# A change to a kernel

A Trainium2 kernel in raw Bass. Each change is traced through the code before it is run; then its result is given, and at the end why.

## The inputs

The reference program's inputs, by name, type and shape:

~~~text
L0_attn_hidden_states: float32 [1, 1024, 512]
L0_attn_Wq_a: float32 [512, 192]
L0_attn_q_a_ln_w: float32 [192]
L0_attn_Wq_b: float32 [192, 6144]
L0_attn_Wkv_a: float32 [512, 128]
L0_attn_kv_a_ln_w: float32 [64]
L0_attn_Wkv_b: float32 [64, 8192]
L0_attn_Wo: float32 [4096, 512]
L0_ffn_gate_w: float32 [1792, 512]
L0_ffn_gate_su: float32 [1792, 4]
L0_ffn_gate_sv: float32 [4, 512]
L0_ffn_up_w: float32 [1792, 512]
L0_ffn_up_su: float32 [1792, 4]
L0_ffn_up_sv: float32 [4, 512]
L0_ffn_down_w: float32 [512, 1792]
L0_ffn_down_su: float32 [512, 4]
L0_ffn_down_sv: float32 [4, 1792]
L1_attn_attn_qkvw: float32 [512, 1536]
L1_attn_attn_qkvb: float32 [1536]
L1_attn_attn_ow: float32 [512, 512]
L1_attn_attn_ob: float32 [512]
L1_ffn_qweight: int32 [512, 512]
L1_ffn_scales: float32 [8192, 1]
L1_ffn_zeros: float32 [8192, 1]
L1_ffn_bias: float32 [512]
~~~

## The kernel

This version passes the check below. Parts that the changes do not touch are left out, as marked.

~~~python
import concourse.bass as bass
from concourse import mybir
from contextlib import ExitStack
F32 = mybir.dt.float32
F32R = mybir.dt.float32r
BF16 = mybir.dt.bfloat16
I32 = mybir.dt.int32
ALU = mybir.AluOpType
ACT = mybir.ActivationFunctionType
AX = mybir.AxisListType
P = 128
S = 1024
D = 512
NT = S // P
ND = D // P
BANK = 512
NHALF = S // BANK
LN_EPS = 1e-5
H = 32
QR, CR = 192, 64
NOPE, ROPE, VD = 128, 64, 128
PAIRS = H // 2
RMS_EPS = 1e-6
MLA_SCALE = float((NOPE + ROPE) ** -0.5)
PACK = 2 * (2 * P + CR + CR + D)
# ... lines 26 to 30 left out
HD = 16
GROUPS = H // 4
MHA_SCALE = float(HD ** -0.5)
QGROUP = 32
def wait(engine, semaphore, value):
    if isinstance(value, int) and value <= 0:
        return
    engine.wait_ge(semaphore, value)
class Semaphores:
    def __init__(self, nc, name):
        self.nc, self.name, self.taken = nc, name, []
# ... lines 42 to 47 left out
def norm_block(nc, name, x, hT, ident, project=None, out_dram=None, x_dram=None, scalar_work=None, vector_work=None,
               sync_work=None, projected=None, sync_first=None, sync_each=None, pool_work=None, following=None, begun=None):
    with ExitStack() as ctx:
        sem = lambda n: ctx.enter_context(nc.semaphore(f"{name}_{n}"))
        sb = lambda n, s, d=F32: ctx.enter_context(nc.sbuf_tensor(f"{name}_{n}", s, d))
# ... lines 53 to 55 left out
        if hT is not None:
            h_ready, ht_ready, ht_used = sem("h_ready"), sem("ht_ready"), sem("ht_used")
# ... lines 58 to 62 left out
        if begun is not None:
            x_tiles, x_in = ((0, NT),), [begun["x_in"]]
        elif x_dram is not None:
            x_tiles = ((0, NT),) if project is not None else ((0, 1), (1, NT))
            x_in = [sem(f"x_in{n}") for n in range(len(x_tiles))]
        py = begun["py"] if begun is not None else [
            ctx.enter_context(nc.psum_tensor(f"{name}_py{i}", [P, D], F32)) for i in range(2)]
        pt = [ctx.enter_context(nc.psum_tensor(f"{name}_pt{i}", [P, ND, P], F32)) for i in range(2)]
# ... lines 71 to 77 stand in the diff
        if x_dram is not None:
            @block.sync
            def _(sp):
                for n, (first, end) in enumerate(x_tiles):
                    sp.dma_start(x[:, first:end, :], x_dram[first * P:end * P, :].rearrange("(t p) d -> p t d", p=P)
                                 ).then_inc(x_in[n], 16)
# ... lines 84 to 212 left out
                sp.wait_ge(x_out, 16 * NT)
        if pool_work is not None:
# ... lines 215 to 221 stand in the diff
        NCH = H * ROPE // BANK
        HPC = BANK // ROPE
        NROT = NT * NCH
        BATCH = 2
        NB = NT // BATCH
        HN = 4
# ... lines 228 to 234 left out
        hn = sb("hn", [P, HN, D])
        stats, mv = sb("stats", [P, NT, 6]), sb("mv", [P, NT, 2])
        ln_std, ln_rstd, ln_eps = sb("ln_std", [P, NT]), sb("ln_rstd", [P, NT]), sb("ln_eps", [P, 1])
        squares = sb("squares", [P, 2, QR + CR])
        ssq, std, rstd = sb("ssq", [P, 2, NT]), sb("std", [P, 2, NT]), sb("rstd", [P, 2, NT])
        q_eps, k_eps = sb("q_eps", [P, 1]), sb("k_eps", [P, 1])
        rope_k = sb("rope_k", [P, NT, 2, ROPE])
# ... lines 242 to 248 stand in the diff
        pq, turned = ps[0:4], [ps[i][:].rearrange("p (k n) -> p k n", k=4) for i in range(6, 8)]
        x_in = [sem(f"x_in{n}") for n in range(1 + NT // 2)]
        ident_in, w_a_in, tables_in, scales_in, w_pe_in, rest_in = (sem(s) for s in (
            "ident_in", "w_a_in", "tables_in", "scales_in", "w_pe_in", "rest_in"))
        var_ready, ln_std_ready, h_ready, ht_ready, ht_used = (sem(s) for s in (
# ... lines 254 to 258 left out
        pe_ready, pt_ready, pt_used = sem("pe_ready"), sem("pt_ready"), sem("pt_used")
        pe_stored = [sem(f"pe_stored{i}") for i in range(2)]
# ... lines 261 to 263 left out
        half = QR - P
        @block.sync
        def _(sp):
            rows = io["x"].rearrange("(t p) d -> p t d", p=P)
            sp.dma_start(x[:, 0:1, :], rows[:, 0:1, :]).then_inc(x_in[0], 16)
            sp.dma_start(ident[:], io["ident"]).then_inc(ident_in, 16)
            sp.dma_start(x[:, 1:2, :], rows[:, 1:2, :]).then_inc(x_in[1], 16)
            sp.dma_start(w_a[:], io["w_a"]).then_inc(w_a_in, 16)
            for t in range(2, NT, 2):
# ... lines 273 to 291 stand in the diff
                pe.wait_ge(h_ready, t + 1)
                wait(pe, ht_used, t - 1)
                for k in range(ND):
                    last = nc.tensor.transpose(pt[t % 2][:, k, :], hn[:, t % HN, k * P:(k + 1) * P], ident[:])
# ... lines 296 to 303 left out
            def turn_parts(b):
                pe.wait_ge(tok_ready, b + 1)
                wait(pe, parts_ready, b)
                for n in range(BATCH):
                    t = b * BATCH + n
                    of = lambda kind: slice((2 * (kind % 2) + n) * P, (2 * (kind % 2) + n + 1) * P)
# ... lines 310 to 314 left out
            def rotary(n):
# ... lines 316 to 323 left out
                tokens, cols = tile_of(t), slice(c * BANK, (c + 1) * BANK)
# ... lines 325 to 330 left out
            def turn_pe(n):
                pe.wait_ge(pe_ready, n + 1)
                wait(pe, pt_used, n - 1)
                for a in range(4):
                    last = nc.tensor.transpose(turned[n % 2][:, a, :], q_pe[:, n % 4, a * P:(a + 1) * P], ident[:])
                last.then_inc(pt_ready, 1)
# ... lines 337 to 345 left out
            for n in range(NROT):
                rotary(n)
                if n == 2:
# ... lines 349 to 356 stand in the diff
                act.wait_ge(var_ready, t + 1)
                nc.scalar.activation(ln_std[:, t:t + 1], mv[:, t, 1:2], ACT.Sqrt, bias=ln_eps[:, 0:1]).then_inc(ln_std_ready, 1)
            def take_h(t):
                act.wait_ge(ht_ready, t + 1)
                nc.scalar.copy(hT[:, :, tile_of(t)], pt[t % 2]).then_inc(ht_used, 1)
# ... lines 362 to 369 left out
            def roots(b):
# ... lines 371 to 374 left out
                nc.scalar.activation(std[:, 1, now], ssq[:, 1, now], ACT.Sqrt, scale=1.0 / CR, bias=k_eps[:, 0:1]
                                     ).then_inc(std_ready, 1)
            def upper(b):
                tt = tokens_of(b)
# ... lines 379 to 388 stand in the diff
                    act.wait_ge(w_pe_in, 48)
                a, cut = n // (WCUT // 2), H * ROPE // (WCUT // 2)
                cols = slice(n % (WCUT // 2) * cut, (n % (WCUT // 2) + 1) * cut)
                nc.scalar.copy(w_pe_hi[:, a, cols], w_pe[:, a, cols]).then_inc(w_hi_ready, 1)
            def take_pe(n):
# ... lines 394 to 400 stand in the diff
                ln_root(t)
# ... lines 402 to 416 left out
            upper(NB - 2)
# ... lines 418 to 423 stand in the diff
            def then(instruction):
# ... lines 425 to 427 left out
            def moments(t):
                if t < 2 or t % 2 == 0:
                    dve.wait_ge(x_in[t if t < 2 else 1 + t // 2], 16)
# ... lines 431 to 438 left out
            def norm_parts(b):
# ... lines 440 to 452 left out
                for t in range(b * BATCH, (b + 1) * BATCH):
                    latent = raw[:, t, QR:QR + CR].unsqueeze(1).to_broadcast([P, 2, CR])
                    outer = ck[:, t, :].rearrange("p (a c) -> p a c", c=CR)[:, 0:3:2, :]
                    nc.vector.tensor_scalar(outer, latent, rstd[:, 1, t:t + 1], None, ALU.mult)
                    last = nc.vector.tensor_scalar(qn[:, t, :], raw[:, t, 0:QR], rstd[:, 0, t:t + 1], None, ALU.mult)
                last.then_inc(tok_ready, 1)
            def lower(b):
# ... lines 460 to 469 stand in the diff
                c, t = divmod(n, NT)
                dve.wait_ge(pq_ready, n + 1)
                wait(dve, pe_ready, n - 1)
# ... lines 473 to 495 left out
            rotate(1)
# ... lines 497 to 502 stand in the diff
            pool.wait_ge(pool_done, 1)
            for n in range(WCUT):
                a, cut = n // (WCUT // 2), H * ROPE // (WCUT // 2)
                rows = slice(0, P if a == 0 else half)
                cols = slice(n % (WCUT // 2) * cut, (n % (WCUT // 2) + 1) * cut)
                pool.wait_ge(w_hi_ready, n + 1)
# ... lines 509 to 514 stand in the diff
                by_two = lambda ap: ap.rearrange("p (i two) -> p i two", two=2)
                for two in range(2):
# ... lines 517 to 551 stand in the diff
        mix_ready, mix_taken, mixed_out = sem("mix_ready"), sem("mix_taken"), sem("mixed_out")
        block = ctx.enter_context(nc.Block())
        SLOTS = 2 * NT
        LAST = PAIRS - 1
# ... lines 556 to 580 left out
        def _(sp):
            def load_weights(i):
                if i:
                    sp.wait_ge(prep_ready, output_no(i - 1) + 1)
                sp.dma_start(w[:], io["w_pairs"][i * P:(i + 1) * P, :]).then_inc(w_in, 16)
            def load_rotary(i):
                wait(sp, pe_lo_ready, 4 * i)
                sp.dma_start(pe32[:], pe_scratch[i]).then_inc(pe_in, 16)
            def spread_rows(i, half):
                n = 2 * i + half
                sp.wait_ge(prep_used, row_no(i, half) + 1)
                sp.dma_start(r_scratch[i, half], row_inverse[:, half, :]).then_inc(row_out, 16)
                sp.wait_ge(row_out, 16 * (n + 1))
                wait(sp, mix_taken, n)
                for e in range(2):
                    row = r_scratch[i, half, 4 * e:4 * e + 4, :].rearrange("t q -> (t q)").unsqueeze(0)
                    sp.dma_start(spread[e * CR:(e + 1) * CR, :], row.to_broadcast([CR, BANK])).then_inc(spread_in, 16)
            def store(i, half):
# ... lines 599 to 606 stand in the diff
            load_rotary(2)
            spread_rows(0, 0)
            load_weights(3)
            for i in range(1, PAIRS):
# ... lines 611 to 630 left out
        def _(pe):
            def prep_absorb(i):
                pe.wait_ge(w_in, 16 * (i + 1))
                wait(pe, prep_used, absorb_no(i))
                for e in range(2):
                    nc.tensor.matmul(prep_ps[:, e * CR:(e + 1) * CR], w_q[:, e, 0:P], w_k[:, e, :], start=True, stop=True)
                    last = nc.tensor.matmul(prep_ps[:, P + e * CR:P + (e + 1) * CR], w_q[:, e, P:2 * P], w_k[:, e, :],
                                            start=True, stop=True)
                last.then_inc(prep_ready, 1)
            def prep_output(i):
                pe.wait_ge(prep_used, output_no(i))
                for e in range(2):
                    last = nc.tensor.matmul(prep_ps[e * CR:(e + 1) * CR, :], w_v[:, e, :], w_o[:, e, :], start=True, stop=True)
                last.then_inc(prep_ready, 1)
            def prep_queries(i, half):
                pe.wait_ge(prep_used, queries_no(i, half))
                h = half_of(half)
                for n, (weights, ranks) in enumerate((
                        (absorbed_hi[:, 0, :], m["q1_hi"][:, h]), (absorbed_hi[:, 0, :], m["q1_lo"][:, h]),
                        (absorbed_lo[:, 0, :], m["q1_hi"][:, h]), (absorbed_hi[:, 1, :], m["q2"][:, h]),
                        (absorbed_lo[:, 1, :], m["q2"][:, h]))):
                    last = nc.tensor.matmul(prep_ps[:], weights, ranks, start=n == 0, stop=n == 4)
                last.then_inc(prep_ready, 1)
# ... lines 654 to 666 left out
                    nc.tensor.matmul(out, q_hi[:, i % 2, e, q], m["kt_hi"][e][:, k], start=True, stop=False)
                    nc.tensor.matmul(out, q_hi[:, i % 2, e, q], m["kt_lo"][e][:, k], start=False, stop=False)
                    last = nc.tensor.matmul(out, q_lo[:, i % 2, e, q], m["kt_hi"][e][:, k], start=False, stop=True)
# ... lines 670 to 689 left out
                        last = nc.tensor.matmul(mix_ps[e * CR:(e + 1) * CR, j * P:BANK], m["ck"][:, j, 0:CR],
                                                low_turned[:, j, e, j * P:BANK], start=j == 0, stop=j == 3)
                last.then_inc(mix_ready, 1)
            def mix_high(i, first, end):
# ... lines 694 to 697 left out
                for j in range(first, end):
                    q0 = max(j - 4, 0) * P
                    for e in range(2):
                        last = nc.tensor.matmul(mix_ps[e * CR:(e + 1) * CR, q0:BANK], m["ck"][:, j, 0:CR],
# ... lines 702 to 713 stand in the diff
                for s in range(SLOTS):
                    for ahead in range(3):
                        if i + ahead < PAIRS:
# ... lines 717 to 740 left out
        def _(act):
            def take_absorbed(i):
                act.wait_ge(prep_ready, absorb_no(i) + 1)
                nc.scalar.copy(absorbed_hi[:].rearrange("p a n -> p (a n)"), prep_ps[:, 0:2 * P]).then_inc(absorbed_ready, 1)
            def take_output(i):
                act.wait_ge(prep_ready, output_no(i) + 1)
                nc.scalar.mul(w_hi[:, i, :], prep_ps[:], m["kw2"][:, 0:1]).then_inc(w_out_ready, 1)
            def take_queries(i, half):
                act.wait_ge(prep_ready, queries_no(i, half) + 1)
                for e in range(2):
                    rows = rows_of(e)[0]
                    last = nc.scalar.copy(q_hi[rows, i % 2, e, half_of(half)], prep_ps[rows, :])
                last.then_inc(q_hi_ready, 1)
            def take_rotary(i, e):
                act.wait_ge(pe_in, 16 * (i + 1))
                rows = rows_of(e)[1]
                nc.scalar.copy(q_hi[rows, i % 2, e, :], pe32[rows, :]).then_inc(pe_hi_ready, 1)
# ... lines 758 to 771 left out
            def take_turned(i, s):
                t, e = divmod(s, 2)
                q = slice(t % 4 * P, (t % 4 + 1) * P)
                if s >= 8:
                    act.wait_ge(turns_ready, groups_before(i, s) + 2)
                    wait(act, mix_ready, 2 * i)
                    nc.scalar.copy(high_turned[:, 4:t + 1, e, q], turn_ps[1][:, 0:t - 3, :]).then_inc(act_turned, 1)
                elif e == 1:
# ... lines 780 to 791 stand in the diff
                    if s:
                        take_turned(i, s - 1)
# ... lines 794 to 812 left out
            act.wait_ge(mix_ready, 2 * PAIRS)
            outputs.upper(act, 0)
# ... lines 815 to 823 stand in the diff
                    last = nc.vector.tensor_tensor(absorbed_lo[rows, a, :], prep_ps[rows, a * P:(a + 1) * P],
                                                   absorbed_hi[rows, a, :].bitcast(F32), ALU.subtract)
                last.then_inc(prep_used, 1)
            def lower_output(i):
                dve.wait_ge(w_out_ready, i + 1)
                nc.vector.scalar_tensor_tensor(w_lo[:, i, :], prep_ps[:], m["kw2"][:, 0:1], w_hi[:, i, :].bitcast(F32),
                                               ALU.mult, ALU.subtract).then_inc(prep_used, 1)
            def lower_queries(i, half):
                dve.wait_ge(q_hi_ready, 2 * i + half + 1)
                for e in range(2):
                    rows = rows_of(e)[0]
                    place = (rows, i % 2, e, half_of(half))
                    last = nc.vector.tensor_tensor(q_lo[place], prep_ps[rows, :], q_hi[place].bitcast(F32), ALU.subtract)
                last.then_inc(prep_used, 1)
# ... lines 838 to 844 left out
            def take_turned(i, s):
# ... lines 846 to 851 left out
                elif e == 0:
                    dve.wait_ge(turns_ready, groups_before(i, s) + 1)
                    wait(dve, mix_ready, 2 * i - 1)
                    nc.vector.tensor_copy(low_turned[:, 0:t + 1, e, q], turn_ps[0][:, 0:t + 1, :]).then_inc(dve_turned, 1)
            def invert(i, half):
                dve.wait_ge(probs_ready, SLOTS * i + 8 * (half + 1))
                if i:
                    dve.wait_ge(prep_ready, row_no(i - 1, half) + 1)
                nc.vector.reciprocal(inverse[:, half, :], sums[:, i % 2, half, :]).then_inc(inverse_ready, 1)
            def take_mix(i, half):
                n = 2 * i + half
                dve.wait_ge(mix_ready, n + 1)
# ... lines 864 to 873 stand in the diff
                    if s + 1 < SLOTS:
                        take_max(i, s + 1)
# ... lines 876 to 900 left out
            outputs.lower(dve, 0)
            take_mix(LAST, 1)
# ... lines 903 to 910 stand in the diff
                        rows = rows_of(e)[1]
                        place = (rows, i % 2, e, half_of(half))
                        nc.gpsimd.tensor_tensor(q_lo[place], pe32[rows, half_of(half)], q_hi[place].bitcast(F32), ALU.subtract
                                                ).then_inc(pe_lo_ready, 1)
# ... lines 915 to 922 left out
class Outputs:
    def __init__(self, nc, layer, m, a_scratch, py):
        sem = lambda n: layer.enter_context(nc.semaphore(f"mo_{n}"))
        self.nc, self.m, self.a_scratch, self.py = nc, m, a_scratch, py
        self.a_hi_ready, self.a_lo_ready, self.used, self.x_in = sem("a_hi_ready"), sem("a_lo_ready"), sem("a_used"), sem("x_in")
    def part(self, name, t):
        return self.m[name][:, t % 2, :, :].rearrange("p a n -> p (a n)")
    def load(self, sp, t):
        wait(sp, self.a_lo_ready, t - 1)
        sp.dma_start(self.m["a_in"][:, t % 2, :], self.a_scratch[t].rearrange("p i q -> p (i q)")).then_inc(self.m["a_loaded"][t % 2], 16)
# ... lines 933 to 938 left out
        self.nc.vector.tensor_tensor(self.part("a_lo", t), self.m["a_in"][:, t % 2, :], self.part("a_hi", t).bitcast(F32), ALU.subtract
                                     ).then_inc(self.a_lo_ready, 1)
    def project(self, pe, t, out):
        pe.wait_ge(self.a_lo_ready, t + 1)
        hi, lo, w_hi, w_lo = (self.m[n] for n in ("a_hi", "a_lo", "w_hi", "w_lo"))
# ... lines 944 to 947 left out
def mla_output(nc, io, ident, m, h, sides, w_in, work, outputs, x_dram_out):
    with ExitStack() as ctx:
        sem = lambda n: ctx.enter_context(nc.semaphore(f"mo_{n}"))
        sb = lambda n, s, d=F32: ctx.enter_context(nc.sbuf_tensor(f"mo_{n}", s, d))
# ... lines 952 to 961 left out
        def sync_each(sp, t):
# ... lines 963 to 968 left out
        def pool_work(pool):
            pool.dma_start(sides_f[:, 0:LEFT], io["sides_left"]).then_inc(sides_in, 16)
            pool.dma_start(sides_f[:, LEFT:LEFT + DOWN], io["sides_right"]).then_inc(sides_in, 16)
            pool.wait_ge(sides_in, 32)
            nc.gpsimd.tensor_copy(sides_hi[:].bitcast(F32R), sides_f[:]).then_inc(sides_split, 1)
            pool.wait_ge(sides_split, 1)
# ... lines 975 to 981 stand in the diff
        sb = lambda n, s, dt=F32: ctx.enter_context(nc.sbuf_tensor(f"ff_{n}", s, dt))
        hT_hi, hT_lo = h
        w, gated = ffn_weights(work), work[:, 6 * D:].rearrange("p (a n) -> p a n", a=2)
        w_hi, w_lo = sb("w_hi", [P, 2, 2 * D], F32R), sb("w_lo", [P, 2, 2 * D], F32R)
# ... lines 986 to 1002 left out
        def _(pe):
            def scales(it):
                wait(pe, scaled, it)
                of = slice(it * P, (it + 1) * P)
# ... lines 1007 to 1072 left out
class Products:
    def __init__(self, nc, ctx, stage, io, h, at, free):
        sem = lambda s: ctx.enter_context(nc.semaphore(f"ai_{s}"))
        sb = lambda n, s, dt=F32: ctx.enter_context(nc.sbuf_tensor(f"ai_{n}", s, dt))
        block = lambda n, dt, number: at(f"ai_{n}", [P, ND, D], dt, "d", number * ND * D)
        self.nc, self.io, self.h, self.free = nc, io, h, free
        self.w = [block(f"w{c}", F32, c) for c in range(3)]
        self.w_hi = [block(f"w_hi{c}", F32R, n) for c, n in enumerate((3, 4, 0))]
        self.w_lo = [block(f"w_lo{c}", F32R, n) for c, n in enumerate((5, 6, 1))]
# ... lines 1082 to 1084 left out
        self.banks = [stage.enter_context(nc.psum_tensor(f"ah_score{i}", [P, 2, BANK], F32)) for i in range(2)]
        self.w_in, self.bias_in = [sem(f"w_in{c}") for c in range(3)], sem("bias_in")
# ... lines 1087 to 1093 left out
        half, kind = r // 2, 1 - r % 2
# ... lines 1095 to 1102 left out
    def load(self, sp):
        w = self.io["qkv_w"]
        self.free(sp)
        for c in (1, 0):
            sp.dma_start(self.w[c][:, :, 0:P], w[:, :, c * D:c * D + P]).then_inc(self.w_in[0], 16)
        for c in (1, 0):
            sp.dma_start(self.w[c][:, :, P:D], w[:, :, c * D + P:(c + 1) * D]).then_inc(self.w_in[1], 16)
        sp.dma_start(self.bias[:, 0:3 * ND], self.io["bias_qkv"]).then_inc(self.bias_in, 16)
        sp.dma_start(self.w[2][:], w[:, :, 2 * D:3 * D]).then_inc(self.w_in[2], 16)
    def upper(self, act, i):
        raw, hi, _ = self.piece(i)
# ... lines 1114 to 1122 left out
        raw, hi, lo = self.piece(i)
# ... lines 1124 to 1169 left out
        kind, blk, half = self.place(n)
        first = (kind * ND + blk) * P
        for part in range(2):
# ... lines 1173 to 1180 left out
class Shares:
    def __init__(self, nc, layer, scratch, parts, bias, at, place):
        sem = lambda n: layer.enter_context(nc.semaphore(f"as_{n}"))
        sb = lambda n, s, d=F32: layer.enter_context(nc.sbuf_tensor(f"as_{n}", s, d))
        self.nc, self.inverse_rows = nc, scratch["inverse_mha"]
        self.hi, self.lo, self.bias = *parts, bias
        self.c, self.spread = (at(f"as_{n}", [P, S], F32, place, i * S) for i, n in enumerate(("c", "spread")))
        self.sums = [sb(f"sums{i}", [P, 16]) for i in range(NHALF)]
        self.inverse = [sb(f"inverse{i}", [P, 16]) for i in range(NHALF)]
        self.sums_in, self.inverse_out = ([sem(f"{n}{i}") for i in range(NHALF)] for n in ("sums_in", "inverse_out"))
        self.c_in, self.spread_in = ([[sem(f"{n}_{r}{i}") for i in range(NHALF)] for r in range(2)] for n in ("c_in", "spread_in"))
        self.inverse_ready, self.multiplied, self.hi_ready, self.ready = (
            sem(n) for n in ("inverse_ready", "multiplied", "hi_ready", "ready"))
# ... lines 1194 to 1196 left out
        rows, cols = self.place(g, half)
# ... lines 1198 to 1208 left out
        g, half = divmod(b, NHALF)
# ... lines 1210 to 1213 left out
        rows, cols = self.place(g, half)
# ... lines 1215 to 1221 left out
        rows, cols = self.place(g, half)
# ... lines 1223 to 1236 left out
def mha_tail(nc, ctx, ident, x, later, shares, out_dram, at, banks, started):
    sem = lambda n: ctx.enter_context(nc.semaphore(f"at_{n}"))
    sb = lambda n, s, d=F32: ctx.enter_context(nc.sbuf_tensor(f"at_{n}", s, d))
# ... lines 1240 to 1242 left out
    yn, zn, hn = (at(f"at_{n}", [P, 2, D], F32, "down_hi", 2 * D * i) for i, n in enumerate(("yn", "zn", "hn")))
    hT_hi, hT_lo = (at(f"at_{n}", [P, 2, ND, P], F32R, "down_hi", 2 * D * i) for i, n in ((3, "hT_hi"), (4, "hT_lo")))
    py, pz, pt = banks
# ... lines 1246 to 1251 left out
    tokens = lambda t: slice(t * P, (t + 1) * P)
# ... lines 1253 to 1378 left out
def mha_heads(nc, io, scratch, later, shares, products, place, finish):
    with ExitStack() as ctx:
        sem = lambda s: ctx.enter_context(nc.semaphore(f"ah_{s}"))
        sb = lambda n, s, dt=F32: ctx.enter_context(nc.sbuf_tensor(f"ah_{n}", s, dt))
        PARTS = 3 * HD
# ... lines 1384 to 1394 left out
        out, probs, raw, codes, zeros, scales = (place[n] for n in ("out", "probs", "raw", "codes", "zeros", "scales"))
# ... lines 1396 to 1398 left out
        rows = [sb(f"rows{i}", [32, P]) for i in range(NHALF)]
# ... lines 1400 to 1419 left out
        rows_01 = scratch["rows_01"].rearrange("n (h s) -> n h s", h=4)
# ... lines 1421 to 1452 left out
            def load_weights(k):
                if k == 0:
                    sp.wait_ge(products.v_ready, NT)
                wait(sp, weights_used, k)
                sp.dma_start(raw[:], io["o_w"][:, k, :]).then_inc(weights_in, 16)
                sp.dma_start(codes[:], io["qweight"][k * P:(k + 1) * P, :]).then_inc(weights_in, 16)
# ... lines 1459 to 1638 left out
        def _(dve):
# ... lines 1640 to 1661 left out
            m, joined, turned, inverted = 0, 0, 0, 0
# ... lines 1663 to 1682 left out
            for b in range(inverted, NHALF * GROUPS - 1):
                shares.invert(dve, b)
            finish_vector(dve)
def two_layers(nc, io, out_dram):
# ... lines 1687 to 1693 stand in the diff
                   "pe": dram("pe", (PAIRS, P, S)), "inverse": dram("inverse", (PAIRS, 2, 8, P)),
                   "a": dram("a", (NT, P, PAIRS, P))}
        flat_x = x[:].rearrange("p t n -> p (t n)")
        with ExitStack() as first:
# ... lines 1698 to 1700 left out
            shared = sb("shared", [P, 7 * S], F32R)
            w_in = [first.enter_context(nc.semaphore(f"ff_w_in{i}")) for i in range(2)]
            sides = shared[0:3 * RANK, 0:SIDES]
            with ExitStack() as layer:
# ... lines 1705 to 1728 stand in the diff
                offsets["d"] = nc.sbuf_base
                d = sb("d", [P, NI, S])
                offsets["down_hi"] = nc.sbuf_base
# ... lines 1732 to 1751 left out
                def at(name, shape, dtype, place, first):
                    return nc.alloc_sbuf_tensor_at(name, shape, dtype, offset=offsets[place] + 4 * first)
# ... lines 1754 to 1792 left out
    qw, kw = a["L0_attn_q_a_ln_w"], a["L0_attn_kv_a_ln_w"]
    one = np.ones((CR,), np.float32)
# ... lines 1795 to 1802 left out
    mask = np.where(below, np.float32(-1e30), np.float32(0))
    rows = np.arange(P)
# ... lines 1805 to 1830 left out
    io = {k[3:]: nc.dram_tensor(k, v.shape, mybir.dt.from_np(v.dtype), kind="ExternalInput").ap() for k, v in arrays.items()}
# ... lines 1832 to 1835 left out
~~~

## The check

Each version is built for the chip and then run in the instruction-level simulator with its race detector on. The run must end, and the outputs must be finite and agree with the reference within bounds. A version can fail by a data race, a semaphore race, a deadlock, NaN or inf, wrong values, a read of memory that it has not written, or a refusal by the build. The simulator fills memory that was never written with NaN and refuses most reads of bytes that still belong to an earlier tile. The race detector takes semaphore waits and drains, with what follows from them, as order. Queue order serves between TensorE's matmuls and transposes, except in the row-tile case below; on another engine it does not order a compute instruction's write after an earlier compute instruction's read, whatever the distance. It also counts as data races, when nothing orders them, two engines on one PSUM bank and 32-partition quadrant, reads included; two matmuls from different row tiles of one tiling mode into one bank and quadrant; and two Pool instructions in which different Q7 cores both read or both write the same 16 partitions, the cores being counted from each operand's start partition. A wait on an engine's compute instruction covers its earlier compute instructions. Most reads of SBUF or PSUM bytes last written under another tensor's name are refused, padding included.

## Change 1, to the kernel above

~~~diff
--- before.py
+++ after.py
@@ -71,7 +71,7 @@
         stats, mv = sb("stats", [P, 2, 6]), sb("mv", [P, 2, 2])
         std, rstd = sb("std", [P, 2]), sb("rstd", [P, 2])
         eps = sb("eps", [P, 1])
-        yn, hn = sb("yn", [P, D]), sb("hn", [P, 2, D])
+        yn, hn = sb("yn", [P, D]), begun["hn"] if begun is not None else sb("hn", [P, 2, D])
         block = ctx.enter_context(nc.Block())
         norms = (project is not None) + (hT is not None)
         ahead = int(hT is not None and scalar_work is None)
@@ -215,7 +215,7 @@
             @block.gpsimd
             def _(pool):
                 pool_work(pool)
-def front(nc, io, ident, m, x, h, pe_scratch, rows_scratch):
+def front(nc, io, ident, m, x, h, pe_scratch, rows_scratch, first):
     sem = Semaphores(nc, "fr")
     with ExitStack() as ctx:
         sb = lambda n, s, d=F32: ctx.enter_context(nc.sbuf_tensor(f"fr_{n}", s, d))
@@ -242,7 +242,8 @@
         rope_a, rope_b = sb("rope_a", [P, 2, BANK]), sb("rope_b", [P, 2, BANK])
         q_pe = sb("q_pe", [P, 4, BANK])
         pe_out = sb("pe_out", [P, 2, 4, S])
-        ck = m["ck"]
+        ck, mask = m["ck"], sb("mask", [P, P])
+        qw1, qw2, kw = sb("qw1", [P, 1]), sb("qw2", [QR - P, 1]), sb("kw", [P, 2])
         ps = [ctx.enter_context(nc.psum_tensor(f"fr_ps{i}", [P, BANK], F32)) for i in range(8)]
         pt = [ps[i][:].rearrange("p (k n) -> p k n", k=ND) for i in range(2)]
         down, turn = ps[2:4], ps[4:6]
@@ -273,19 +274,27 @@
                 sp.dma_start(x[:, t:t + 2, :], rows[:, t:t + 2, :]).then_inc(x_in[1 + t // 2], 16)
             for dst, src in ((cos[:], io["cos"]), (sin[:], io["sin"])):
                 sp.dma_start(dst, src).then_inc(tables_in, 16)
-            for dst, src in ((m["qw1"][:], io["qw1"]), (m["qw2"][:], io["qw2"]), (m["kw"][:], io["kw"])):
+            for dst, src in ((qw1[:], io["qw1"]), (qw2[:], io["qw2"]), (kw[:], io["kw"])):
                 sp.dma_start(dst, src).then_inc(scales_in, 16)
             for dst, src in ((w_pe[:, 0, :], io["w_pe"][0:P, :]), (w_pe[0:half, 1, :], io["w_pe"][P:QR, :]),
                              (w_pe[half:P, 1, :], io["w_pe"][P:QR, :])):
                 sp.dma_start(dst, src).then_inc(w_pe_in, 16)
-            for dst, src in ((m["kw2"][:], io["kw2"]), (m["mask"][:], io["mask"]), (rows_scratch, io["rows_01"])):
+            for dst, src in ((m["kw2"][:], io["kw2"]), (mask[:], io["mask"]), (rows_scratch, io["rows_01"])):
                 sp.dma_start(dst, src).then_inc(rest_in, 16)
+            sp.wait_ge(h_ready, NT)
+            first.load(sp)
             for c in range(NCH):
-                sp.wait_ge(pt_used, NT * (c + 1))
-                sp.dma_start(pe_scratch[4 * c:4 * c + 4, :, :].rearrange("a p n -> p a n"), pe_out[:, c % 2, :, :]).then_inc(pe_stored[c % 2], 16)
+                for part in range(2):
+                    tokens = slice(part * BANK, (part + 1) * BANK)
+                    sp.wait_ge(pt_used, NT * c + NT // 2 * (part + 1))
+                    sp.dma_start(pe_scratch[4 * c:4 * c + 4, :, tokens].rearrange("a p n -> p a n"), pe_out[:, c % 2, :, tokens]
+                                 ).then_inc(pe_stored[c % 2], 16)
+                if c == 0:
+                    sp.wait_ge(pe_stored[0], 32)
+                    first.load_rotary(sp)
             sp.wait_ge(rest_in, 48)
             for i in range(2):
-                sp.wait_ge(pe_stored[i], 16 * NCH // 2)
+                sp.wait_ge(pe_stored[i], 16 * NCH)
         @block.tensor
         def _(pe):
             def turn_h(t):
@@ -349,8 +358,13 @@
                     turn_parts(NB - 1)
                 if n >= 3:
                     turn_pe(n - 3)
-            for n in range(NROT - 3, NROT):
-                turn_pe(n)
+                if n == NROT // 2:
+                    first.absorb(pe, ps[4][:])
+                    first.output(pe, ps[5][:])
+            for b in range(NHALF):
+                first.queries(pe, b, ps[4 + b][:])
+                turn_pe(NROT - 3 + b)
+            turn_pe(NROT - 1)
         @block.scalar
         def _(act):
             def ln_root(t):
@@ -379,10 +393,10 @@
                 act.wait_ge(turn_ready, b + 1)
                 if b == 0:
                     act.wait_ge(scales_in, 48)
-                nc.scalar.mul(m["q1_hi"][:, tt], turn[0][:, 0:2 * P], m["qw1"][:, 0:1])
-                nc.scalar.mul(m["q2"][0:half, tt], turn[0][0:half, 2 * P:4 * P], m["qw2"][:, 0:1])
+                nc.scalar.mul(m["q1_hi"][:, tt], turn[0][:, 0:2 * P], qw1[:, 0:1])
+                nc.scalar.mul(m["q2"][0:half, tt], turn[0][0:half, 2 * P:4 * P], qw2[:, 0:1])
                 for e in range(2):
-                    last = nc.scalar.mul(m["kt_hi"][e][:, tt], turn[1][:, 2 * e * P:2 * (e + 1) * P], m["kw"][:, e:e + 1])
+                    last = nc.scalar.mul(m["kt_hi"][e][:, tt], turn[1][:, 2 * e * P:2 * (e + 1) * P], kw[:, e:e + 1])
                 last.then_inc(hi_ready, 1)
             def upper_w(n):
                 if n == 0:
@@ -394,7 +408,7 @@
                 c, t = divmod(n, NT)
                 act.wait_ge(pt_ready, n + 1)
                 if t == 0:
-                    wait(act, pe_stored[c % 2], 16 * (c // 2))
+                    wait(act, pe_stored[c % 2], 32 * (c // 2))
                 nc.scalar.copy(pe_out[:, c % 2, :, tile_of(t)], turned[n % 2]).then_inc(pt_used, 1)
             act.wait_ge(eps_set, 1)
             for t in range(2):
@@ -418,6 +432,15 @@
             upper(NB - 1)
             for n in range(NROT):
                 take_pe(n)
+                if n == NROT // 2 - 1:
+                    first.take_absorbed(act, ps[4][:])
+                    first.take_output(act, ps[5][:])
+                if n in (NROT - 4, NROT - 3):
+                    first.take_queries(act, n - (NROT - 4), ps[n - (NROT - 4) + 4][:])
+                if n == NROT - 3:
+                    first.take_rotary(act, 0)
+                    first.take_rotary(act, 1)
+            nc.scalar.activation(ssq[:, 0, 0:1], ln_eps[:], ACT.Exp)
         @block.vector
         def _(dve):
             done = [0]
@@ -460,10 +483,10 @@
                 dve.wait_ge(hi_ready, b + 1)
                 tt = tokens_of(b)
                 for dst, src, scale, upper in (
-                        (m["q1_lo"][:, tt], turn[0][:, 0:2 * P], m["qw1"][:, 0:1], m["q1_hi"][:, tt]),
-                        (m["q2"][half:P, tt], turn[0][0:half, 2 * P:4 * P], m["qw2"][:, 0:1], m["q2"][0:half, tt]),
-                        (m["kt_lo"][0][:, tt], turn[1][:, 0:2 * P], m["kw"][:, 0:1], m["kt_hi"][0][:, tt]),
-                        (m["kt_lo"][1][:, tt], turn[1][:, 2 * P:4 * P], m["kw"][:, 1:2], m["kt_hi"][1][:, tt])):
+                        (m["q1_lo"][:, tt], turn[0][:, 0:2 * P], qw1[:, 0:1], m["q1_hi"][:, tt]),
+                        (m["q2"][half:P, tt], turn[0][0:half, 2 * P:4 * P], qw2[:, 0:1], m["q2"][0:half, tt]),
+                        (m["kt_lo"][0][:, tt], turn[1][:, 0:2 * P], kw[:, 0:1], m["kt_hi"][0][:, tt]),
+                        (m["kt_lo"][1][:, tt], turn[1][:, 2 * P:4 * P], kw[:, 1:2], m["kt_hi"][1][:, tt])):
                     last = nc.vector.scalar_tensor_tensor(dst, src, scale, upper.bitcast(F32), ALU.mult, ALU.subtract)
                 last.then_inc(parts_ready, 1)
             def rotate(n):
@@ -497,6 +520,15 @@
             lower(3)
             for n in range(2, NROT):
                 rotate(n)
+                if n == NROT // 2 + 2:
+                    first.lower_absorbed(dve, ps[4][:])
+                    first.lower_output(dve, ps[5][:])
+                    dve.wait_ge(rest_in, 48)
+                    nc.vector.memset(m["masks"][:, 0:S - P], 0.0)
+                    nc.vector.tensor_copy(m["masks"][:, S - P:S], mask[:])
+            for b in range(NHALF):
+                first.lower_queries(dve, b, ps[4 + b][:])
+            first.lower_rotary(dve, 1)
         @block.gpsimd
         def _(pool):
             nc.gpsimd.memset(w_pe_lo[half:P, 1, :].bitcast(F32), 0.0).then_inc(pool_done, 1)
@@ -509,6 +541,9 @@
                 nc.gpsimd.tensor_tensor(w_pe_lo[rows, a, cols], w_pe[rows, a, cols], w_pe_hi[rows, a, cols].bitcast(F32),
                                         ALU.subtract).then_inc(w_ready, 1)
                 pool.wait_ge(w_ready, n + 1)
+            pool.wait_ge(h_ready, NT)
+            first.zero(pool)
+            pool.wait_ge(first.zeroed, 1)
             for n in range(NROT):
                 pool.wait_ge(pq_used, n + 1)
                 wait(pool, pt_ready, n - 3)
@@ -517,35 +552,115 @@
                     last = nc.gpsimd.tensor_tensor(by_two(q_pe[:, n % 4, :])[:, :, two], by_two(rope_a[:, n % 2, :])[:, :, two],
                                                    by_two(rope_b[:, n % 2, :])[:, :, 1 - two], ALU.add)
                 last.then_inc(pe_ready, 1)
+            pool.wait_ge(pe_ready, NROT)
+            first.lower_rotary(pool, 0)
     sem.clear()
-def mla_heads(nc, io, ident, m, h, pe_scratch, r_scratch, a_scratch, outputs):
+class FirstPair:
+    def __init__(self, nc, layer, io, m, h, pe_scratch):
+        sem = lambda n: layer.enter_context(nc.semaphore(f"fp_{n}"))
+        self.nc, self.io, self.m, self.pe_scratch = nc, io, m, pe_scratch
+        self.q_hi, self.q_lo = (part[:].rearrange("p (i e) n -> p i e n", i=2) for part in h)
+        self.w_in, self.pe_in, self.zeroed = sem("w_in"), sem("pe_in"), sem("zeroed")
+        self.prep_ready, self.prep_used, self.absorbed_ready, self.w_out_ready, self.q_hi_ready = (
+            sem(n) for n in ("prep_ready", "prep_used", "absorbed_ready", "w_out_ready", "q_hi_ready"))
+        self.pe_hi_ready, self.pe_lo_ready = sem("pe_hi_ready"), sem("pe_lo_ready")
+        w = m["w"]
+        self.w_q = w[:, 0:4 * P].rearrange("p (e r) -> p e r", e=2)
+        self.w_k = w[:, 4 * P:4 * P + 2 * CR].rearrange("p (e c) -> p e c", e=2)
+        self.w_v = w[:, 4 * P + 2 * CR:4 * P + 4 * CR].rearrange("p (e c) -> p e c", e=2)
+        self.w_o = w[:, 4 * P + 4 * CR:PACK].rearrange("p (e n) -> p e n", e=2)
+        self.latent = [slice(e * CR, (e + 1) * CR) for e in range(2)]
+        self.rotary = [slice((1 - e) * CR, (2 - e) * CR) for e in range(2)]
+    def load(self, sp):
+        sp.dma_start(self.m["w"][:], self.io["w_pairs"][0:P, :]).then_inc(self.w_in, 16)
+    def load_rotary(self, sp):
+        sp.dma_start(self.m["pe32"][:], self.pe_scratch[0]).then_inc(self.pe_in, 16)
+    def zero(self, pool):
+        self.nc.gpsimd.memset(self.m["absorbed_lo"][QR - P:P, 1, :].bitcast(F32), 0.0).then_inc(self.zeroed, 1)
+    def absorb(self, pe, bank):
+        pe.wait_ge(self.w_in, 16)
+        for e in range(2):
+            self.nc.tensor.matmul(bank[:, e * CR:(e + 1) * CR], self.w_q[:, e, 0:P], self.w_k[:, e, :], start=True, stop=True)
+            last = self.nc.tensor.matmul(bank[:, P + e * CR:P + (e + 1) * CR], self.w_q[:, e, P:2 * P], self.w_k[:, e, :],
+                                         start=True, stop=True)
+        last.then_inc(self.prep_ready, 1)
+    def output(self, pe, bank):
+        for e in range(2):
+            last = self.nc.tensor.matmul(bank[e * CR:(e + 1) * CR, :], self.w_v[:, e, :], self.w_o[:, e, :], start=True, stop=True)
+        last.then_inc(self.prep_ready, 1)
+    def queries(self, pe, half, bank):
+        if half == 0:
+            pe.wait_ge(self.zeroed, 1)
+        pe.wait_ge(self.prep_used, 1 + half)
+        absorbed_hi, absorbed_lo, h = self.m["absorbed_hi"], self.m["absorbed_lo"], slice(half * BANK, (half + 1) * BANK)
+        for n, (weights, ranks) in enumerate((
+                (absorbed_hi[:, 0, :], self.m["q1_hi"][:, h]), (absorbed_hi[:, 0, :], self.m["q1_lo"][:, h]),
+                (absorbed_lo[:, 0, :], self.m["q1_hi"][:, h]), (absorbed_hi[:, 1, :], self.m["q2"][:, h]),
+                (absorbed_lo[:, 1, :], self.m["q2"][:, h]))):
+            last = self.nc.tensor.matmul(bank, weights, ranks, start=n == 0, stop=n == 4)
+        last.then_inc(self.prep_ready, 1)
+    def take_absorbed(self, act, bank):
+        act.wait_ge(self.prep_ready, 1)
+        self.nc.scalar.copy(self.m["absorbed_hi"][:].rearrange("p a n -> p (a n)"), bank[:, 0:2 * P]).then_inc(self.absorbed_ready, 1)
+    def take_output(self, act, bank):
+        act.wait_ge(self.prep_ready, 2)
+        self.nc.scalar.mul(self.m["w_hi"][:, 0, :], bank, self.m["kw2"][:, 0:1]).then_inc(self.w_out_ready, 1)
+    def take_queries(self, act, half, bank):
+        act.wait_ge(self.prep_ready, 3 + half)
+        for e in range(2):
+            rows = self.latent[e]
+            last = self.nc.scalar.copy(self.q_hi[rows, 0, e, half * BANK:(half + 1) * BANK], bank[rows, :])
+        last.then_inc(self.q_hi_ready, 1)
+    def take_rotary(self, act, e):
+        act.wait_ge(self.pe_in, 16)
+        rows = self.rotary[e]
+        self.nc.scalar.copy(self.q_hi[rows, 0, e, :], self.m["pe32"][rows, :]).then_inc(self.pe_hi_ready, 1)
+    def lower_absorbed(self, dve, bank):
+        dve.wait_ge(self.absorbed_ready, 1)
+        for a, rows in enumerate((slice(0, P), slice(0, QR - P))):
+            last = self.nc.vector.tensor_tensor(self.m["absorbed_lo"][rows, a, :], bank[rows, a * P:(a + 1) * P],
+                                                self.m["absorbed_hi"][rows, a, :].bitcast(F32), ALU.subtract)
+        last.then_inc(self.prep_used, 1)
+    def lower_output(self, dve, bank):
+        dve.wait_ge(self.w_out_ready, 1)
+        self.nc.vector.scalar_tensor_tensor(self.m["w_lo"][:, 0, :], bank, self.m["kw2"][:, 0:1], self.m["w_hi"][:, 0, :].bitcast(F32),
+                                            ALU.mult, ALU.subtract).then_inc(self.prep_used, 1)
+    def lower_queries(self, dve, half, bank):
+        dve.wait_ge(self.q_hi_ready, half + 1)
+        for e in range(2):
+            rows = self.latent[e]
+            place = (rows, 0, e, slice(half * BANK, (half + 1) * BANK))
+            last = self.nc.vector.tensor_tensor(self.q_lo[place], bank[rows, :], self.q_hi[place].bitcast(F32), ALU.subtract)
+        last.then_inc(self.prep_used, 1)
+    def lower_rotary(self, engine, half):
+        engine.wait_ge(self.pe_hi_ready, 2)
+        of = slice(half * BANK, (half + 1) * BANK)
+        for e in range(2):
+            rows = self.rotary[e]
+            (self.nc.vector if half else self.nc.gpsimd).tensor_tensor(
+                self.q_lo[rows, 0, e, of], self.m["pe32"][rows, of], self.q_hi[rows, 0, e, of].bitcast(F32), ALU.subtract
+            ).then_inc(self.pe_lo_ready, 1)
+def mla_heads(nc, io, ident, m, h, pe_scratch, r_scratch, a_scratch, outputs, first):
     sem = Semaphores(nc, "mh")
     with ExitStack() as ctx:
         sb = lambda n, s, d=F32: ctx.enter_context(nc.sbuf_tensor(f"mh_{n}", s, d))
-        w_hi, w_lo, a_in = m["w_hi"], m["w_lo"], m["a_in"]
-        low_turned = a_in.rearrange("p a n -> p (a n)").rearrange("p (j e q) -> p j e q", j=4, e=2)
+        w_hi, w_lo = m["w_hi"], m["w_lo"]
+        low_turned, absorbed_hi, absorbed_lo, mask = (m[n] for n in ("low_turned", "absorbed_hi", "absorbed_lo", "masks"))
         high_turned, w, pe32, probs = (m[n] for n in ("high_turned", "w", "pe32", "probs"))
-        w_q = w[:, 0:4 * P].rearrange("p (e r) -> p e r", e=2)
-        w_k = w[:, 4 * P:4 * P + 2 * CR].rearrange("p (e c) -> p e c", e=2)
-        w_v = w[:, 4 * P + 2 * CR:4 * P + 4 * CR].rearrange("p (e c) -> p e c", e=2)
-        w_o = w[:, 4 * P + 4 * CR:PACK].rearrange("p (e n) -> p e n", e=2)
-        absorbed_hi, absorbed_lo = sb("absorbed_hi", [P, 2, 2 * CR], F32R), sb("absorbed_lo", [P, 2, 2 * CR], F32R)
+        w_q, w_k, w_v, w_o = first.w_q, first.w_k, first.w_v, first.w_o
         q_hi, q_lo = (part[:].rearrange("p (i e) n -> p i e n", i=2) for part in h)
         minus_max = sb("minus_max", [P, 4])
         sums, inverse = sb("sums", [P, 2, 2, 8]), sb("inverse", [P, 2, 8])
         row_inverse = sb("row_inverse", [8, 2, P])
         spread = sb("spread", [P, BANK])
         mixed = sb("mixed", [P, BANK])
-        mask = sb("mask", [P, S], BF16)
         score_ps = m["score_ps"]
         turn_ps = [ctx.enter_context(nc.psum_tensor(f"mh_turn{i}", [P, 4, P], F32)) for i in range(2)]
         mix_ps = ctx.enter_context(nc.psum_tensor("mh_mix", [P, BANK], F32))
         prep_ps = ctx.enter_context(nc.psum_tensor("mh_prep", [P, BANK], F32))
-        consts, zeroed = sem("consts"), sem("zeroed")
-        w_in, pe_in = sem("w_in"), sem("pe_in")
-        prep_ready, prep_used = sem("prep_ready"), sem("prep_used")
-        absorbed_ready, w_out_ready, q_hi_ready = sem("absorbed_ready"), sem("w_out_ready"), sem("q_hi_ready")
-        pe_hi_ready, pe_lo_ready = sem("pe_hi_ready"), sem("pe_lo_ready")
+        w_in, pe_in, prep_ready, prep_used = first.w_in, first.pe_in, first.prep_ready, first.prep_used
+        absorbed_ready, w_out_ready, q_hi_ready = first.absorbed_ready, first.w_out_ready, first.q_hi_ready
+        pe_hi_ready, pe_lo_ready = first.pe_hi_ready, first.pe_lo_ready
         scores_ready, max_ready, probs_ready = sem("scores_ready"), sem("max_ready"), sem("probs_ready")
         turns_ready, dve_turned, act_turned = sem("turns_ready"), sem("dve_turned"), sem("act_turned")
         inverse_ready, row_out, spread_in = sem("inverse_ready"), sem("row_out"), sem("spread_in")
@@ -599,8 +714,6 @@
                 sp.wait_ge(mix_taken, 2 * i + half + 1)
                 tiles = a_scratch[4 * half:4 * half + 4, :, i, :].rearrange("t p q -> p t q")
                 sp.dma_start(tiles, mixed[:].rearrange("p (t q) -> p t q", t=4)).then_inc(mixed_out, 16)
-            load_weights(0)
-            load_rotary(0)
             load_weights(1)
             load_rotary(1)
             load_weights(2)
@@ -702,12 +815,6 @@
                                                 high_turned[:, j, e, q0:BANK], start=j == 0, stop=j == NT - 1)
                 if end == NT:
                     last.then_inc(mix_ready, 1)
-            pe.wait_ge(consts, 2)
-            pe.wait_ge(zeroed, 1)
-            prep_absorb(0)
-            prep_output(0)
-            prep_queries(0, 0)
-            prep_queries(0, 1)
             scores(0, 0)
             scores(0, 1)
             for i in range(PAIRS):
@@ -780,12 +887,6 @@
                     act.wait_ge(turns_ready, groups_before(i, s) + 1)
                     wait(act, mix_ready, 2 * i - 1)
                     nc.scalar.copy(low_turned[:, 0:t + 1, e, q], turn_ps[1][:, 0:t + 1, :]).then_inc(act_turned, 1)
-            take_absorbed(0)
-            take_rotary(0, 0)
-            take_rotary(0, 1)
-            take_output(0)
-            take_queries(0, 0)
-            take_queries(0, 1)
             for i in range(PAIRS):
                 for s in range(SLOTS):
                     exp(i, s)
@@ -815,9 +916,6 @@
             outputs.upper(act, 1)
         @block.vector
         def _(dve):
-            nc.vector.memset(mask[:, 0:S - P], 0.0).then_inc(consts, 1)
-            nc.vector.tensor_copy(mask[:, S - P:S], m["mask"][:]).then_inc(consts, 1)
-            dve.wait_ge(consts, 2)
             def lower_absorbed(i):
                 dve.wait_ge(absorbed_ready, i + 1)
                 for a, rows in enumerate((slice(0, P), TAIL)):
@@ -864,10 +962,6 @@
                 dve.wait_ge(spread_in, 32 * (n + 1))
                 wait(dve, mixed_out, 16 * n)
                 nc.vector.tensor_tensor(mixed[:], mix_ps[:], spread[:], ALU.mult).then_inc(mix_taken, 1)
-            lower_absorbed(0)
-            lower_output(0)
-            lower_queries(0, 0)
-            lower_queries(0, 1)
             take_max(0, 0)
             for i in range(PAIRS):
                 for s in range(SLOTS):
@@ -903,8 +997,7 @@
             outputs.lower(dve, 1)
         @block.gpsimd
         def _(pool):
-            nc.gpsimd.memset(absorbed_lo[QR - P:P, 1, :].bitcast(F32), 0.0).then_inc(zeroed, 1)
-            for i in range(PAIRS):
+            for i in range(1, PAIRS):
                 pool.wait_ge(pe_hi_ready, 2 * (i + 1))
                 for half in range(2):
                     for e in range(2):
@@ -975,7 +1068,7 @@
             nc.gpsimd.tensor_tensor(sides_lo[:].bitcast(F32R), sides_f[:], sides_hi[:], ALU.subtract).then_inc(sides_split, 1)
         norm_block(nc, "n1", x, h, ident, out_dram=x_dram_out, project=outputs.project, scalar_work=outputs.upper,
                    vector_work=outputs.lower, sync_work=outputs.load, projected=outputs.used, sync_first=sync_first,
-                   sync_each=sync_each, pool_work=pool_work, begun={"py": outputs.py, "x_in": outputs.x_in})
+                   sync_each=sync_each, pool_work=pool_work, begun={"py": outputs.py, "x_in": outputs.x_in, "hn": m["hn"]})
 def ffn_inner(nc, io, h, sides, w_in, work, d, down_hi, down_lo):
     with ExitStack() as ctx:
         sem = lambda s: ctx.enter_context(nc.semaphore(f"ff_{s}"))
@@ -1687,7 +1780,9 @@
     with ExitStack() as ctx:
         sb = lambda n, s, dt=F32: ctx.enter_context(nc.sbuf_tensor(n, s, dt))
         dram = lambda n, shape: nc.dram_tensor(f"{n}_scratch", shape, F32, kind="Internal").ap()
-        ident, x = sb("ident", [P, P]), sb("x", [P, NT, D])
+        ident = sb("ident", [P, P])
+        x_at = nc.sbuf_base
+        x = sb("x", [P, NT, D])
         x_dram_out = dram("x", (S, D))
         scratch = {"qk": dram("qk", (2, 2 * D, S)), "rows_01": dram("rows_01", (2, 4 * S)),
                    "inverse_mha": dram("inverse_mha", (GROUPS, NHALF, P, 16)),
@@ -1705,24 +1800,32 @@
                 sb = lambda n, s, dt=F32: layer.enter_context(nc.sbuf_tensor(n, s, dt))
                 ranks = [shared[:, n * S:(n + 1) * S] for n in range(7)]
                 m = {"q1_hi": ranks[0], "q1_lo": ranks[1], "q2": ranks[2], "kt_hi": ranks[3:5], "kt_lo": ranks[5:7],
-                     "ck": sb("ck", [P, NT, 3 * CR]), "qw1": sb("qw1", [P, 1]), "qw2": sb("qw2", [QR - P, 1]),
-                     "kw": sb("kw", [P, 2]), "kw2": sb("kw2", [P, 1]), "mask": sb("mask", [P, P])}
-                front(nc, io, ident, m, x, h, scratch["pe"], scratch["rows_01"])
-                m["w_hi"], m["w_lo"] = sb("w_vo_hi", [P, PAIRS, D], F32R), sb("w_vo_lo", [P, PAIRS, D], F32R)
-                turned, buffers = nc.sbuf_base, nc.sbuf_base + 4 * NT * 2 * BANK
-                m["high_turned"], space = sb("high_turned", [P, NT, 2, BANK]), sb("pair_space", [P, 2 * S + PACK + S])
-                at = lambda name, shape, dtype, offset: nc.alloc_sbuf_tensor_at(name, shape, dtype, offset=offset)
-                m["a_hi"] = at("mo_a_hi", [P, 2, PAIRS, P], F32R, turned)
-                m["a_lo"] = at("mo_a_lo", [P, 2, PAIRS, P], F32R, turned + 4 * 2 * PAIRS * P)
-                m["probs"], m["w"] = at("mh_probs", [P, 2, S], F32, buffers), at("mh_w", [P, PACK], F32, buffers + 4 * 2 * S)
-                m["pe32"] = at("mh_pe32", [P, S], F32, buffers + 4 * (2 * S + PACK))
-                m["x"] = at("mo_x", [P, NT, D], F32, buffers)
+                     "ck": sb("ck", [P, NT, 3 * CR]),
+                     "kw2": sb("kw2", [P, 1])}
+                at = lambda name, shape, dtype, place, first=0: nc.alloc_sbuf_tensor_at(name, shape, dtype, offset=place + 4 * first)
+                weights_at = (nc.sbuf_base + 31) // 32 * 32
+                turned_at = weights_at + 4 * 2 * PAIRS * D
+                buffers_at = turned_at + 4 * NT * 2 * BANK
+                m["w_hi"], m["w_lo"] = (at(f"w_vo_{n}", [P, PAIRS, D], F32R, weights_at, i * PAIRS * D) for i, n in enumerate(("hi", "lo")))
+                m["w"], m["pe32"] = at("mh_w", [P, PACK], F32, x_at), at("mh_pe32", [P, S], F32, x_at, PACK)
+                m["absorbed_hi"], m["absorbed_lo"] = (at(f"mh_absorbed_{n}", [P, 2, 2 * CR], F32R, x_at, PACK + S + i * 4 * CR)
+                                                      for i, n in enumerate(("hi", "lo")))
+                m["masks"] = at("mh_masks", [P, S], BF16, x_at, PACK + S + 8 * CR)
+                first_pair = FirstPair(nc, layer, io, m, h, scratch["pe"])
+                front(nc, io, ident, m, x, h, scratch["pe"], scratch["rows_01"], first_pair)
+                space = sb("mla_space", [P, (weights_at - nc.sbuf_base) // 4 + 2 * PAIRS * D + NT * 2 * BANK + 2 * S + 4 * 2 * BANK])
+                m["high_turned"] = at("mh_high_turned", [P, NT, 2, BANK], F32, turned_at)
+                m["probs"], m["low_turned"] = at("mh_probs", [P, 2, S], F32, buffers_at), at("mh_low_turned", [P, 4, 2, BANK], F32, buffers_at, 2 * S)
+                m["x"] = at("mo_x", [P, NT, D], F32, buffers_at)
+                m["hn"] = at("mo_hn", [P, 2, D], F32, buffers_at, NT * D)
+                m["a_hi"] = at("mo_a_hi", [P, 2, PAIRS, P], F32R, turned_at)
+                m["a_lo"] = at("mo_a_lo", [P, 2, PAIRS, P], F32R, turned_at, 2 * PAIRS * P)
                 m["score_ps"] = [layer.enter_context(nc.psum_tensor(f"mh_score{i}", [P, S], F32)) for i in range(2)]
                 m["a_in"] = flat_x.rearrange("p (a n) -> p a n", a=2)
                 m["a_loaded"] = [layer.enter_context(nc.semaphore(f"a_loaded{n}")) for n in range(2)]
                 m["sides_in"] = layer.enter_context(nc.semaphore("sides_in"))
                 outputs = Outputs(nc, layer, m, scratch["a"], [m["score_ps"][0][:, n * BANK:(n + 1) * BANK] for n in range(2)])
-                mla_heads(nc, io, ident, m, h, scratch["pe"], scratch["inverse"], scratch["a"], outputs)
+                mla_heads(nc, io, ident, m, h, scratch["pe"], scratch["inverse"], scratch["a"], outputs, first_pair)
                 mla_output(nc, io, ident, m, h, sides, w_in, flat_x, outputs, x_dram_out)
             with ExitStack() as layer:
                 sb = lambda n, s, dt=F32: layer.enter_context(nc.sbuf_tensor(n, s, dt))
~~~

### Trace

Step 1. Hunks in order.
- norm_block: `hn` may come from `begun["hn"]`.
- front: takes `first`; `mask`, `qw1`, `qw2`, `kw` become front tensors.
- front sync: waits `h_ready`, loads `w` into x's bytes; pe stores split in two (`pe_stored` now 32 per c); `first.load_rotary`; final wait 16*NCH.
- front PE: absorb and output into ps[4], ps[5] at n=16; queries at the end.
- front ACT: scales from local tensors; `pe_stored` wait doubled; take_absorbed and take_output after take_pe(15); queries, rotary and a dummy Exp at the end.
- front DVE: lower_absorbed, lower_output, then a `rest_in` wait and the masks after rotate(18).
- front Pool: zero, lower_rotary(pool, 0).
- FirstPair: new class and `fp_` semaphores.
- mla_heads: pair 0's preparation removed, names taken from `first` and `m`; Pool starts at i=1.
- mla_output: passes `hn`.
- two_layers: new fixed addresses for w, pe32, absorbed, masks (over x), weights, turned and buffers.

Step 2. Space over x. x holds 8*512 = 4096 words per partition. PACK = 2*(256+64+64+512) = 1792, pe32 ends at 2816, the absorbed parts end at 3328, and masks (1024 bf16, 512 words) end at 3840. All of it fits. The buffers hold probs 2048 + low_turned 4096 = 6144 words; x (4096) plus hn (1024) end at 5120. That fits too.

Step 3. May w overwrite x before its last read? `sp.wait_ge(h_ready, NT)` precedes `first.load(sp)`. h_ready is what PE waits on before reading hn, so NT of them follow the normalisation of every x tile; the incrementing line is left out. Pool's memset has the same wait. ACT writes absorbed_hi after prep_ready, which follows w_in, which follows h_ready. DVE writes absorbed_lo after absorbed_ready, on the same chain. The masks come after that wait as well.

Step 4. pe store counts. NCH = 2048/512 = 4, NROT = 32. For c=0, the two parts wait pt_used 4 and 8; for c=1, 12 and 16; for c=3, 28 and 32. Each buffer gets 2 DMAs for each of 2 values of c: 64 = 16*NCH. ACT at c=2 waits 32*(2//2) = 32, which both halves of c=0 must supply, since c=2's stores are not yet issued. `sp.wait_ge(pe_stored[0], 32)` precedes the read of pe_scratch[0]. Counts agree.

Step 5. Banks ps[4], ps[5] at PE n=16. The earlier readers are upper(3) on ACT and lower(3) on DVE. lower(3) waits hi_ready and stands before rotate(2) in DVE's queue. Pool takes pq_used n+1 for tile n; PE's rotary reuses four pq banks, but its wait is left out (lines 316 to 323). PE's turn_pe(13) waits pe_ready 14, Pool's pe_ready 14 follows pq_used 14, and the pq increments belong to the rotate calls, so DVE has passed lower(3). A wait on a compute instruction covers earlier compute instructions of that engine, so the reuse is ordered.

Step 6. Could the new waits deadlock? DVE after rotate(18) waits absorbed_ready. ACT reaches take_absorbed after take_pe(15), which needs pt_ready 16, from PE's turn_pe(15) at n=18. That needs rotary(18) and pe_ready 16, which rest on rotates at or below 15. PE's absorb at n=16 needs only w_in. No cycle appears. queries(0) waits prep_used 1, queries(1) waits 2, both given by the lowerings after rotate(18); the last turn_pe calls follow. ACT's take_queries(0) after take_pe(28) needs prep_ready 3: PE issues queries(0) after turn_pe(28), so that order is consistent.

Step 7. Who orders kw2? The new front reads it: take_output on ACT is `scalar.mul(self.m["w_hi"][:, 0, :], bank, self.m["kw2"][:, 0:1])` behind only `act.wait_ge(self.prep_ready, 2)`. kw2 is written by the sync DMA `(m["kw2"][:], io["kw2"])`, which increments rest_in. Does prep_ready 2 imply rest_in? prep_ready comes from PE after w_in 16. w_in comes from a later DMA, issued by sp after `sp.wait_ge(h_ready, NT)`, and sp does not wait rest_in before that. The sync wait `sp.wait_ge(rest_in, 48)` stands after the whole c loop.

Step 8. Does issue order of the two DMAs help? The DMA page of the Trainium skill states that two DMAs through the same engine are not ordered and that only the full completion count shows that data landed. So w landing says nothing of kw2. The h_ready chain concerns x, hn and the x_in semaphores, not rest_in.

Step 9. Any other path from rest_in to ACT? ACT's printed waits up to n=15 are eps_set, var_ready, ht_ready, turn_ready, scales_in, w_pe_in and pt_ready. scales_in and w_pe_in are other DMAs' semaphores. ACT lines 362 to 374 and 402 to 416 are left out. In front before the change, none of rest_in's three destinations (kw2, mask, rows_scratch) appears in a printed compute instruction, and the printed waiter was sp at the end.

Step 10. DVE has the same gap. After rotate(18) the lines run `first.lower_absorbed`, `first.lower_output(dve, ps[5][:])`, and only then `dve.wait_ge(rest_in, 48)`. lower_output reads `self.m["kw2"][:, 0:1]` as its scalar, behind `w_out_ready` alone. The wait guards mask, not kw2. Both reads of kw2 are thus unordered against the DMA write. In the old heads those reads came after front's sync wait and block end.

Step 11. Remaining places. The w_hi and w_lo addresses start at front's own base, so pair 0's slices land on front tensors whose order (lines 228 to 234) is left out; this cannot be settled. m["a_in"] covers all of x, so outputs.load(1) writes the masks' bytes late in the heads; the issuing sync lines are left out, so that also stays open. absorbed_lo rows 64 to 127 of part 1 are zeroed by Pool and rows 0 to 63 written by DVE, and queries waits `zeroed`. pe_lo_ready reaches 4 from two Pool and two DVE increments, the count that the heads expect per pair.

Step 12. Weighing. The fault in steps 7 to 10 exists on every schedule as missing order, though in time kw2 probably lands long before the read, so values would be right and no NaN need appear. A detector that takes only semaphores and drains as order should report the ACT read of kw2 against its DMA first. The aliasing questions of step 11, if real, would mostly be races as well. The forecast is a data race.

Verdict before the run: it fails with a data race (chance of passing: 12 in 100).

### Result

The version passed the check.

## Why change 1 passed

A near version failed with a data race:

~~~text
RaceCondition: Serialization hazard (Pool instruction with Q7 core 4 writing SBUF partitions 64-79 then Pool instruction with Q7 core 0 writing SBUF partitions 64-79): the earlier instruction is Pool instruction #16 and engine Pool is only synchronized with Pool instructions through #14 when the current instruction issues; two Q7 cores both reading, or both writing, the same 16 SBUF partitions at the same time can corrupt data and hang the Pool engine (seen on trn2 hardware). Make the Pool engine wait for the earlier instruction's completion before it issues the current one.
Earlier instruction:
[cut]
~~~

From that version to this one:

~~~diff
--- before.py
+++ after.py
@@ -542,4 +542,7 @@
                                         ALU.subtract).then_inc(w_ready, 1)
                 pool.wait_ge(w_ready, n + 1)
+            pool.wait_ge(h_ready, NT)
+            first.zero(pool)
+            pool.wait_ge(first.zeroed, 1)
             for n in range(NROT):
                 pool.wait_ge(pq_used, n + 1)
@@ -550,7 +553,5 @@
                                                    by_two(rope_b[:, n % 2, :])[:, :, 1 - two], ALU.add)
                 last.then_inc(pe_ready, 1)
-                if n == 0:
-                    pool.wait_ge(h_ready, NT)
-                    first.zero(pool)
+            pool.wait_ge(pe_ready, NROT)
             first.lower_rotary(pool, 0)
     sem.clear()
~~~

The riskiest place is Pool's queue in `front`, around the new `first.zero(pool)`. That memset writes `absorbed_lo[QR - P:P, 1, :]`, which starts at partition 64, so core 0 has partitions 64-79. The adds into `q_pe` start at partition 0, so there core 4 has 64-79. The rule, from the check and the message: two Pool instructions in which different cores write the same 16 partitions need a completion wait or an explicit drain between them. Queue order does not supply it.

The near version put `first.zero(pool)` after the two adds of `n == 0`, behind `pool.wait_ge(h_ready, NT)`, which concerns other work. Its message has core 4 then core 0 on 64-79, synchronized only through #14. The pair is likely the second add (#16) and the memset.

Here the memset follows `pool.wait_ge(w_ready, n + 1)`, and `pool.wait_ge(first.zeroed, 1)` holds the adds behind it. `pool.wait_ge(pe_ready, NROT)` does the same for `lower_rotary(pool, 0)`, whose e=0 rows are 64 to 127. Without it, `pe_hi_ready` reaches back only to `take_pe(29)`, so to `pe_ready` 30 of 32. That second exposure, alone, was not run. The two `lower_rotary` instructions cover partitions 64 to 127 and 0 to 63, with no 16 partitions in common, so they do not clash.

On a chip. No chip run of this version is shown, and a pass in the simulator leaves that open.

The trace in hindsight. No step tested Pool's neighbours. Step 11 only noted that queries waits `zeroed`, without comparing start partitions 64 and 0, although the check states the core rule.

The verdict came from steps 7 to 10, which took `self.m["kw2"][:, 0:1]` as unordered; the passing version does not have that race. Step 8 leaned on the DMA page's statement that two DMAs are not ordered, and missed its other one: a semaphore increment lands only after every earlier write from that SDMA engine. `kw2` and `w` are both 128-partition DMAs from sp, so by that page's rule each uses all 16 engines. With `w_in` at 16, each engine's earlier `kw2` writes have landed. The check's rule that a wait on an engine's compute instruction covers its earlier compute instructions does not speak of sp's DMAs; that the detector credits the page's rule here is likely. ACT reads after `prep_ready` 2, which follows `w_in`, and DVE after `w_out_ready`.

To carry over. When a Pool instruction starting at partition 64 is placed among ones starting at 0, recount the cores from each start and, where different cores both read or both write the same 16 partitions, find a completion wait or a drain between the two, on both sides. Before calling a DMA's destination unordered, check whether a later DMA from the same issuer, on the same 16 engines, is waited for in full.
